# Completion waits on the GpSimd instruction stream around the second-layer weight residuals, in a hand-synchronised two-layer group-norm and attention kernel

A Trainium2 kernel in raw Bass, reviewed for correctness before it was run.

## The reference

~~~python
import numpy as np
import jax
import jax.numpy as jnp
def _softmax(x, axis=-1):
    return jax.nn.softmax(x, axis=axis)
def _gelu(x):
    return jax.nn.gelu(x, approximate=True)
def _silu(x):
    return jax.nn.silu(x)
def _sigmoid(x):
    return jax.nn.sigmoid(x)
def _layernorm(x, axis=-1, eps=1e-05):
    m = jnp.mean(x, axis=axis, keepdims=True)
    v = jnp.var(x, axis=axis, keepdims=True)
    return (x - m) / jnp.sqrt(v + eps)
def _scatter_add(tgt, idx, src, axis=0):
    return tgt.at[idx].add(src)
def _segment_sum(src, seg, n):
    return jax.ops.segment_sum(src, seg, n)
kernel_name = 'mk_conv_seq_d2_conv_nhwc256_r4_544317'
def setup_inputs(seed: int=0):
    np.random.seed(seed)
    _w = jnp.asarray
    def _rec_inputs():
        import jax
        import jax.numpy as jnp
        _gk = jax.random.key(seed)
        x = -0.0002928 + 1 * jax.random.normal(jax.random.fold_in(_gk, 1), (4, 16, 16, 64), jnp.float32)
        return x
    x = _rec_inputs()
    def _L0_conv_setup():
        import jax, jax.numpy as jnp
        import numpy as np
        N_GROUPS = 8
        N_HEADS = 4
        EPS = 1e-05
        def _group_norm(x, scale, bias):
            B, H, W, C = x.shape
            g = N_GROUPS
            xg = x.reshape(B, H, W, g, C // g)
            mean = xg.mean(axis=(1, 2, 4), keepdims=True)
            var = xg.var(axis=(1, 2, 4), keepdims=True)
            xn = ((xg - mean) * jax.lax.rsqrt(var + EPS)).reshape(B, H, W, C)
            return xn * scale + bias
        key = jax.random.key(seed)
        ks = jax.random.split(key, 4)
        B, H, W, C = (4, 16, 16, 64)
        x = jax.random.normal(ks[0], (B, H, W, C), dtype=jnp.float32)
        gn_scale = jnp.ones((C,), dtype=jnp.float32)
        gn_bias = jnp.zeros((C,), dtype=jnp.float32)
        w_qkv = jax.random.normal(ks[1], (C, 3 * C), dtype=jnp.float32) * C ** (-0.5)
        w_out = jax.random.normal(ks[2], (C, C), dtype=jnp.float32) * C ** (-0.5)
        b_out = jnp.zeros((C,), dtype=jnp.float32)
        return {'x': x, 'gn_scale': gn_scale, 'gn_bias': gn_bias, 'w_qkv': w_qkv, 'w_out': w_out, 'b_out': b_out}
    _L0_conv_all = _L0_conv_setup()
    _L0_conv_in = {k: v for k, v in _L0_conv_all.items() if k in ('gn_scale', 'gn_bias', 'w_qkv', 'w_out', 'b_out')}
    del _L0_conv_all
    def _L1_conv_setup():
        import jax, jax.numpy as jnp
        import numpy as np
        UNITS = 64
        GROUPS = 8
        EPS = 0.001
        def group_norm(x, gamma, beta, groups=GROUPS, eps=EPS):
            B, H, W, C = x.shape
            xg = x.reshape(B, H, W, groups, C // groups)
            mean = xg.mean(axis=(1, 2, 4), keepdims=True)
            var = xg.var(axis=(1, 2, 4), keepdims=True)
            xn = (xg - mean) * jax.lax.rsqrt(var + eps)
            xn = xn.reshape(B, H, W, C)
            return xn * gamma + beta
        key = jax.random.key(seed)
        ks = jax.random.split(key, 10)
        B, H, W, C = (4, 16, 16, UNITS)
        s = 1.0 / np.sqrt(C)
        x = jax.random.normal(ks[0], (B, H, W, C), dtype=jnp.float32)
        return {'x': x, 'gamma': jnp.ones((C,), jnp.float32), 'beta': jnp.zeros((C,), jnp.float32), 'Wq': jax.random.uniform(ks[1], (C, C), jnp.float32, -s, s), 'bq': jnp.zeros((C,), jnp.float32), 'Wk': jax.random.uniform(ks[2], (C, C), jnp.float32, -s, s), 'bk': jnp.zeros((C,), jnp.float32), 'Wv': jax.random.uniform(ks[3], (C, C), jnp.float32, -s, s), 'bv': jnp.zeros((C,), jnp.float32), 'Wp': jax.random.uniform(ks[4], (C, C), jnp.float32, -1e-05, 1e-05), 'bp': jnp.zeros((C,), jnp.float32)}
    _L1_conv_all = _L1_conv_setup()
    _L1_conv_in = {k: v for k, v in _L1_conv_all.items() if k in ('gamma', 'beta', 'Wq', 'bq', 'Wk', 'bk', 'Wv', 'bv', 'Wp', 'bp')}
    del _L1_conv_all
    return {'x': x, 'L0_conv_gn_scale': _L0_conv_in['gn_scale'], 'L0_conv_gn_bias': _L0_conv_in['gn_bias'], 'L0_conv_w_qkv': _L0_conv_in['w_qkv'], 'L0_conv_w_out': _L0_conv_in['w_out'], 'L0_conv_b_out': _L0_conv_in['b_out'], 'L1_conv_gamma': _L1_conv_in['gamma'], 'L1_conv_beta': _L1_conv_in['beta'], 'L1_conv_Wq': _L1_conv_in['Wq'], 'L1_conv_bq': _L1_conv_in['bq'], 'L1_conv_Wk': _L1_conv_in['Wk'], 'L1_conv_bk': _L1_conv_in['bk'], 'L1_conv_Wv': _L1_conv_in['Wv'], 'L1_conv_bv': _L1_conv_in['bv'], 'L1_conv_Wp': _L1_conv_in['Wp'], 'L1_conv_bp': _L1_conv_in['bp']}
def reference(x, L0_conv_gn_scale, L0_conv_gn_bias, L0_conv_w_qkv, L0_conv_w_out, L0_conv_b_out, L1_conv_gamma, L1_conv_beta, L1_conv_Wq, L1_conv_bq, L1_conv_Wk, L1_conv_bk, L1_conv_Wv, L1_conv_bv, L1_conv_Wp, L1_conv_bp):
    import jax
    import jax.numpy as jnp
    def _L0_conv_ref(x, gn_scale, gn_bias, w_qkv, w_out, b_out):
        import jax, jax.numpy as jnp
        import numpy as np
        N_GROUPS = 8
        N_HEADS = 4
        EPS = 1e-05
        def _group_norm(x, scale, bias):
            B, H, W, C = x.shape
            g = N_GROUPS
            xg = x.reshape(B, H, W, g, C // g)
            mean = xg.mean(axis=(1, 2, 4), keepdims=True)
            var = xg.var(axis=(1, 2, 4), keepdims=True)
            xn = ((xg - mean) * jax.lax.rsqrt(var + EPS)).reshape(B, H, W, C)
            return xn * scale + bias
        B, H, W, C = x.shape
        hd = C // N_HEADS
        scale = C ** (-0.5)
        xn = _group_norm(x, gn_scale, gn_bias)
        qkv = jnp.einsum('bhwc,cd->bhwd', xn, w_qkv)
        qkv = qkv.reshape(B, H * W, N_HEADS, 3 * hd)
        q, k, v = jnp.split(qkv, 3, axis=-1)
        atten = jnp.einsum('bihd,bjhd->bijh', q, k) * scale
        atten = jax.nn.softmax(atten, axis=2)
        res = jnp.einsum('bijh,bjhd->bihd', atten, v)
        res = res.reshape(B, H, W, C)
        res = jnp.einsum('bhwc,cd->bhwd', res, w_out) + b_out
        return res + xn
    def _L1_conv_ref(x, gamma, beta, Wq, bq, Wk, bk, Wv, bv, Wp, bp):
        import jax, jax.numpy as jnp
        import numpy as np
        UNITS = 64
        GROUPS = 8
        EPS = 0.001
        def group_norm(x, gamma, beta, groups=GROUPS, eps=EPS):
            B, H, W, C = x.shape
            xg = x.reshape(B, H, W, groups, C // groups)
            mean = xg.mean(axis=(1, 2, 4), keepdims=True)
            var = xg.var(axis=(1, 2, 4), keepdims=True)
            xn = (xg - mean) * jax.lax.rsqrt(var + eps)
            xn = xn.reshape(B, H, W, C)
            return xn * gamma + beta
        B, H, W, C = x.shape
        scale = jnp.float32(C) ** (-0.5)
        xn = group_norm(x, gamma, beta)
        n = H * W
        xf = xn.reshape(B, n, C)
        q = xf @ Wq + bq
        k = xf @ Wk + bk
        v = xf @ Wv + bv
        attn = jnp.einsum('bnc,bmc->bnm', q, k) * scale
        attn = jax.nn.softmax(attn, axis=-1)
        out = jnp.einsum('bnm,bmc->bnc', attn, v)
        out = out @ Wp + bp
        return xn + out.reshape(B, H, W, C)
    def _gn(v, G=32, eps=1e-05):
        B_, H_, W_, C_ = v.shape
        g = v.reshape(B_, H_, W_, G, C_ // G)
        m = jnp.mean(g, axis=(1, 2, 4), keepdims=True)
        s = jnp.var(g, axis=(1, 2, 4), keepdims=True)
        return ((g - m) / jnp.sqrt(s + eps)).reshape(v.shape)
    def _ln_c(v, eps=1e-06):
        m = jnp.mean(v, axis=-1, keepdims=True)
        s = jnp.var(v, axis=-1, keepdims=True)
        return (v - m) / jnp.sqrt(s + eps)
    def _ln_t(v, eps=1e-05):
        m = jnp.mean(v, axis=-1, keepdims=True)
        s = jnp.var(v, axis=-1, keepdims=True)
        return (v - m) / jnp.sqrt(s + eps)
    def _to_tokens(v):
        B_, H_, W_, C_ = v.shape
        return v.reshape(B_, H_ * W_, C_)
    def _from_tokens(t, like):
        return t.reshape(like.shape)
    x = _L0_conv_ref(x, L0_conv_gn_scale, L0_conv_gn_bias, L0_conv_w_qkv, L0_conv_w_out, L0_conv_b_out)
    x = _L1_conv_ref(x, L1_conv_gamma, L1_conv_beta, L1_conv_Wq, L1_conv_bq, L1_conv_Wk, L1_conv_bk, L1_conv_Wv, L1_conv_bv, L1_conv_Wp, L1_conv_bp)
    return x
_drawn_inputs = setup_inputs
def setup_inputs(seed=0):
    import zlib
    import numpy as np
    out = dict(_drawn_inputs(seed))
    spreads = {'L0_conv_gn_scale': (1.0, 0.2),
     'L0_conv_gn_bias': (0.0, 0.1),
     'L0_conv_b_out': (0.0, 0.1),
     'L1_conv_gamma': (1.0, 0.2),
     'L1_conv_beta': (0.0, 0.1),
     'L1_conv_bq': (0.0, 2.0),
     'L1_conv_bk': (0.0, 0.8),
     'L1_conv_bv': (0.0, 2.0),
     'L1_conv_bp': (0.0, 0.1)}
    factors = {'L1_conv_Wq': 64.0, 'L1_conv_Wk': 64.0, 'L1_conv_Wv': 64.0, 'L1_conv_Wp': 64.0}
    for name, (base, spread) in spreads.items():
        noise = np.random.default_rng([zlib.crc32(name.encode()), seed]).standard_normal(out[name].shape)
        drawn = base * np.exp(spread * noise) if base else spread * noise
        out[name] = jnp.asarray(drawn.astype(out[name].dtype))
    for name, factor in factors.items():
        out[name] = (out[name] * factor).astype(out[name].dtype)
    return out
~~~

## The kernel before

This version failed with a data race:

~~~text
RaceCondition: Serialization hazard (Pool instruction with Q7 core 0 writing SBUF partitions 64-79 then Pool instruction with Q7 core 4 writing SBUF partitions 64-79): the earlier instruction is Pool instruction #16 and engine Pool is only synchronized with Pool instructions through #13 when the current instruction issues; two Q7 cores both reading, or both writing, the same 16 SBUF partitions at the same time can corrupt data and hang the Pool engine (seen on trn2 hardware). Make the Pool engine wait for the earlier instruction's completion before it issues the current one.
Earlier instruction:
I-83 :  PL TensorTensor wait:S[xhi_ready]>=4 out=[dt.float32r@xs0_set+66304:[[1024, 64], [1, 256]]] in=[dt.float32@xn0_set+768:[[1024, 64], [1, 256]], dt.float32@xs0_set+768:[[1024, 64], [1, 256]]] op=AluOpType.subtract  update:S[xs_ready]++1
Current instruction:
I-85 :  PL TensorTensor wait:S[w1_hi]>=2 out=[dt.float32r@wq1_l_set:[[128, 128], [1, 128]]] in=[dt.float32@par_set+1040:[[1552, 128], [1, 128]], dt.float32@wq1_h_set:[[128, 128], [1, 128]]] op=AluOpType.subtract  update:S[w1_lo]++1
~~~

~~~python
from contextlib import ExitStack
import numpy as np
import concourse.bass as bass
from concourse import mybir
F32 = mybir.dt.float32
F32R = mybir.dt.float32r
ALU = mybir.AluOpType
ACT = mybir.ActivationFunctionType
AX_X = mybir.AxisListType.X
B, N, C = 4, 256, 64
HALF = 128
HEADS = 4
HD = C // HEADS
PAIRS = HEADS // 2
GROUPS = 8
SCALE = float(C) ** -0.5
EPS0, EPS1 = 1e-5, 1e-3
HW = 32
RING = 4
_cols = {}
_width = [0]
def _place(*names_and_widths):
    for name, width in names_and_widths:
        _cols[name] = (_width[0], _width[0] + width)
        _width[0] += width
    return _width[0]
END_A = _place(("ident", 128), ("group", C), ("vec", 16))
END_B = _place(("qk", 4 * 128), ("v0", C), ("ksub", 128))
WIDTH = _place(("out0", C), ("eye2", C), ("q1", 128), ("k1", 128), ("v1t", 128), ("p1", C), ("bp", C))
V_SCALE0, V_BIAS0, V_SCALE1, V_BIAS1, V_BQ, V_BK, V_BV, V_QMASK = range(8)
def tokens(dram):
    return dram.rearrange("b h w c -> b (h w) c").rearrange("b (p t) c -> p b (t c)", t=2)
def build(nc, x, params, out):
    with ExitStack() as ctx:
        def sb(name, shape, dt=F32):
            return ctx.enter_context(nc.sbuf_tensor(name, shape, dt))
        def sem(name):
            return ctx.enter_context(nc.semaphore(name))
        par = sb("par", [128, WIDTH])
        def P(name):
            a, z = _cols[name]
            return par[:, a:z]
        def V(i, rows=C):
            a = _cols["vec"][0] + i
            return par[0:rows, a:a + 1]
        xin = sb("xin", [128, B, HALF])
        wqk_h, wqk_l = sb("wqk_h", [128, 4, 128], F32R), sb("wqk_l", [128, 4, 128], F32R)
        wv0_h, wv0_l = sb("wv0_h", [128, C], F32R), sb("wv0_l", [128, C], F32R)
        wq1_h, wq1_l = sb("wq1_h", [128, 128], F32R), sb("wq1_l", [128, 128], F32R)
        wk1_h, wk1_l = sb("wk1_h", [128, 128], F32R), sb("wk1_l", [128, 128], F32R)
        wvn_h = sb("wvn_h", [128, 2, C], F32R)
        wvp_l = sb("wvp_l", [128, C], F32R)
        ident = sb("ident", [128, 128], F32R)
        ksub = sb("ksub", [128, 128], F32R)
        eye_y = sb("eye_y", [128, 2, C], F32R)
        row = sb("row", [1, C])
        ones_row = sb("ones_row", [1, 128])
        half = sb("half", [C, B])
        bn = sb("bn", [C, 2, B, 6])
        mv = sb("mv", [C, 2, B, 2])
        dev = sb("dev", [C, 2, B])
        spread = sb("spread", [C, 2, B])
        nmean = sb("nmean", [C, 2, B])
        var = sb("var", [C, 2, B])
        rstd = sb("rstd", [C, 2, B])
        sc = sb("sc", [C, 2, B])
        tb = sb("tb", [C, 2, B])
        xn0 = sb("xn0", [C, B, N])
        xs0 = sb("xs0", [128, B, N], F32R)
        qs = sb("qs", [128, B, PAIRS, N], F32R)
        ks = sb("ks", [128, B, PAIRS, N], F32R)
        v0 = sb("v0", [128, B, 2, HEADS, HW])
        nmax = sb("nmax", [128, B, HEADS, 2], F32R)
        pt = sb("pt", [128, B, HEADS, 2, N])
        ot = sb("ot", [128, B, N])
        rden = sb("rden", [128, B, 8])
        rn = sb("rn", [128, B, 8, 32])
        rt = sb("rt", [128, B, N])
        xn1 = sb("xn1", [C, B, N])
        xs1 = sb("xs1", [128, B, N], F32R)
        qs1 = sb("qs1", [128, B, N], F32R)
        kh1, kl1 = sb("kh1", [128, B, N], F32R), sb("kl1", [128, B, N], F32R)
        vn = sb("vn", [128, B, 2, 2, C + 1])
        nmax1 = sb("nmax1", [128, B, 2], F32R)
        pt1 = sb("pt1", [128, B, 2, N])
        rden1 = sb("rden1", [128, B, 2])
        res = sb("res", [128, B, 2, C])
        ring = [ctx.enter_context(nc.psum_tensor(f"ring{i}", [128, 2, N], F32)) for i in range(RING)]
        bank_q = ctx.enter_context(nc.psum_tensor("bank_q", [128, 512], F32))
        bank_k = ctx.enter_context(nc.psum_tensor("bank_k", [128, 512], F32))
        bank_y = ctx.enter_context(nc.psum_tensor("bank_y", [128, 512], F32))
        bank_o = ctx.enter_context(nc.psum_tensor("bank_o", [128, 512], F32))
        HOP = N
        x_in = [sem(f"x_in{i}") for i in range(2)]
        a_in, b_in, c_in = sem("a_in"), sem("b_in"), sem("c_in")
        out_sent = sem("out_sent")
        const_ready = sem("const_ready")
        w0_hi, w0_lo, w1_hi, w1_lo = sem("w0_hi"), sem("w0_lo"), sem("w1_hi"), sem("w1_lo")
        wvp_made, wvp_hi, wvp_ready = sem("wvp_made"), sem("wvp_hi"), sem("wvp_ready")
        xt_ready = sem("xt_ready")
        mean_ready, mean_hop = sem("mean_ready"), sem("mean_hop")
        spread_ready, spread_hop = sem("spread_ready"), sem("spread_hop")
        var_ready, rstd_ready = sem("var_ready"), sem("rstd_ready")
        tb_ready = sem("tb_ready")
        xn_ready, xhi_ready = sem("xn_ready"), sem("xhi_ready")
        xs_ready0, xs_ready = sem("xs_ready0"), sem("xs_ready")
        q_made, k_made, k_less, v_made = sem("q_made"), sem("k_made"), sem("k_less"), sem("v_made")
        q_hi, k_hi = sem("q_hi"), sem("k_hi")
        q_ready, k_ready, v_ready = sem("q_ready"), sem("k_ready"), sem("v_ready")
        s_made, s_max = sem("s_made"), sem("s_max")
        t_made, exp_done = sem("t_made"), sem("exp_done")
        pv_made, ot_ready, rt_ready, y_made = sem("pv_made"), sem("ot_ready"), sem("rt_ready"), sem("y_made")
        xn1_ready, xhi1_ready, xs1_ready = sem("xn1_ready"), sem("xhi1_ready"), sem("xs1_ready")
        q1_made, k1_made = sem("q1_made"), sem("k1_made")
        q1_hi, k1_hi, vn_ready = sem("q1_hi"), sem("k1_hi"), sem("vn_ready")
        q1_ready, k1_ready = sem("q1_ready"), sem("k1_ready")
        s1_made, s1_max = sem("s1_made"), sem("s1_max")
        t1_made, exp1_done, pv1_made = sem("t1_made"), sem("exp1_done"), sem("pv1_made")
        res_ready = sem("res_ready")
        dve_step = sem("dve_step")
        ROUNDS = range(-2, B + 2)
        def images(r):
            return [i if 0 <= i < B else None for i in (r, r + 1, r + 2, r - 1, r - 2)]
        ring_order, o_order = [("X", b) for b in range(B)], []
        q_order, k_order = [("WV", 0)], []
        for r in ROUNDS:
            b, n, m, l, k = images(r)
            for h in range(HEADS):
                ring_order += [("S", n, h)] * (n is not None) + [("T", b, h)] * (b is not None)
                ring_order += [("S1", k)] * (k is not None and h == 1) + [("T1", k)] * (k is not None and h == 3)
            o_order += [("PV1", k)] * (k is not None) + [("PV", b)] * (b is not None)
            q_order += [("QV1", l)] * (l is not None) + [("Q", m), ("V", m)] * (m is not None)
            k_order += [("K1", l)] * (l is not None) + [("K", m)] * (m is not None)
        read_by = {"X": xn_ready, "S": s_max, "T": exp_done, "S1": s1_max, "T1": exp1_done,
                   "WV": wvp_ready, "Q": q_ready, "V": v_ready, "QV1": q1_ready,
                   "K": k_ready, "K1": k1_ready, "PV": ot_ready, "PV1": res_ready}
        def bank(*key):
            return ring[ring_order.index(key) % RING]
        def wait_bank(pe, order, *key):
            i = order.index(key) - (RING if order is ring_order else 1)
            if i >= 0:
                kind, b, *h = order[i]
                pe.wait_ge(read_by[kind], b * HEADS + h[0] + 1 if h else b + 1)
        CHAINS = [(0, 0, 1), (0, 1, B)] + [(1, b, b + 1) for b in range(B)]
        block = ctx.enter_context(nc.Block())
        @block.sync
        def _(sp):
            sp.dma_start(xin[:, 0:1, :], tokens(x)[:, 0:1, :]).then_inc(x_in[0], 16)
            sp.dma_start(xin[:, 1:B, :], tokens(x)[:, 1:B, :]).then_inc(x_in[1], 16)
            sp.dma_start(par[:, END_B:WIDTH], params[:, END_B:WIDTH]).then_inc(c_in, 16)
            for b in range(B):
                sp.wait_ge(res_ready, b + 1)
                sp.dma_start(tokens(out)[:, b, :], res[:, b, :, :].rearrange("p t c -> p (t c)")).then_inc(out_sent, 16)
            sp.wait_ge(out_sent, 16 * B)
        @block.gpsimd
        def _(pool):
            nc.gpsimd.memset(half[:], -0.5).then_inc(const_ready, 1)
            nc.gpsimd.memset(ones_row[:], 1.0).then_inc(const_ready, 1)
            nc.gpsimd.memset(v0[:], 1.0).then_inc(const_ready, 1)
            nc.gpsimd.memset(rn[:, :, :, HD:HD + 1], 1.0).then_inc(const_ready, 1)
            nc.gpsimd.memset(rn[:, :, :, HD + 1:32], 0.0).then_inc(const_ready, 1)
            nc.gpsimd.memset(vn[:], 1.0).then_inc(const_ready, 1)
            def inverse_std(i):
                layer, a, z = CHAINS[i]
                pool.wait_ge(const_ready, 1)
                pool.wait_ge(var_ready, i + 1)
                nc.gpsimd.tensor_tensor(rstd[:, layer, a:z], var[:, layer, a:z], half[:, a:z],
                                        ALU.pow).then_inc(rstd_ready, 1)
            def x_lo(b):
                pool.wait_ge(xhi_ready, b + 1)
                nc.gpsimd.tensor_tensor(xs0[C:128, b, :], xn0[:, b, :], xs0[0:C, b, :].bitcast(F32),
                                        ALU.subtract).then_inc(xs_ready, 1)
            inverse_std(0)
            inverse_std(1)
            for b in range(1, B):
                x_lo(b)
            pool.wait_ge(w1_hi, 2)
            nc.gpsimd.tensor_tensor(wq1_l[:], P("q1"), wq1_h[:].bitcast(F32), ALU.subtract).then_inc(w1_lo, 1)
            nc.gpsimd.tensor_tensor(wk1_l[:], P("k1"), wk1_h[:].bitcast(F32), ALU.subtract).then_inc(w1_lo, 1)
            for b in range(B):
                inverse_std(2 + b)
        @block.scalar
        def _(act):
            act.dma_start(par[:, 0:END_A], params[:, 0:END_A]).then_inc(a_in, 16)
            act.dma_start(par[:, END_A:END_B], params[:, END_A:END_B]).then_inc(b_in, 16)
            def weights0_hi():
                act.wait_ge(b_in, 16)
                nc.scalar.copy(wqk_h[:], P("qk").rearrange("p (m c) -> p m c", m=4)).then_inc(w0_hi, 1)
                nc.scalar.copy(wv0_h[:], P("v0")).then_inc(w0_hi, 1)
            def constants():
                nc.scalar.copy(ksub[:], P("ksub")).then_inc(w0_hi, 1)
                nc.scalar.copy(ident[:], P("ident")).then_inc(w0_hi, 1)
            def weights1_hi():
                act.wait_ge(c_in, 16)
                nc.scalar.copy(wq1_h[:], P("q1")).then_inc(w1_hi, 1)
                nc.scalar.copy(wk1_h[:], P("k1")).then_inc(w1_hi, 1)
                nc.scalar.copy(wvn_h[:, 1, :], P("eye2")).then_inc(w1_hi, 1)
                nc.scalar.copy(eye_y[:, 0, :], P("eye2")).then_inc(w1_hi, 1)
                nc.scalar.copy(eye_y[:, 1, :], P("eye2")).then_inc(w1_hi, 1)
            def weights_vp():
                act.wait_ge(wvp_made, 1)
                nc.scalar.copy(wvn_h[:, 0, :], bank_q[:, N:N + C]).then_inc(wvp_hi, 1)
            def x_norm(b):
                act.wait_ge(tb_ready, 1 if b == 0 else 2)
                nc.scalar.activation(xn0[:, b, :], bank("X", b)[0:C, 0, :], ACT.Identity,
                                     bias=tb[:, 0, b:b + 1], scale=sc[:, 0, b:b + 1]).then_inc(xn_ready, 1)
                act.wait_ge(xn_ready, b + 1)
                nc.scalar.copy(xs0[0:C, b, :], xn0[:, b, :]).then_inc(xhi_ready, 1)
            def q_hi_(b):
                act.wait_ge(q_made, b + 1)
                nc.scalar.copy(qs[:, b, :, :], bank_q[:, :].rearrange("p (m n) -> p m n", m=PAIRS)).then_inc(q_hi, 1)
            def k_hi_(b):
                act.wait_ge(k_made, b + 1)
                nc.scalar.copy(ks[:, b, :, :], bank_k[:, :].rearrange("p (m n) -> p m n", m=PAIRS)).then_inc(k_hi, 1)
            def k_lo(b):
                act.wait_ge(k_less, b + 1)
                nc.scalar.copy(ks[:, b, :, :], bank_k[:, :].rearrange("p (m n) -> p m n", m=PAIRS)).then_inc(k_ready, 1)
            def v_copy(b):
                act.wait_ge(const_ready, 3)
                act.wait_ge(v_made, b + 1)
                nc.scalar.copy(v0[:, b, :, :, 0:HD],
                               bank_q[:, 0:2 * C].rearrange("p (t h d) -> p t h d", t=2, h=HEADS)).then_inc(v_ready, 1)
            def exp(b, h):
                act.wait_ge(t_made, HEADS * b + h + 1)
                nc.scalar.activation(pt[:, b, h, :, :], bank("T", b, h)[:, :, :], ACT.Exp,
                                     scale=SCALE).then_inc(exp_done, 1)
            def x_hi1(b):
                act.wait_ge(xn1_ready, b + 1)
                nc.scalar.copy(xs1[0:C, b, :], xn1[:, b, :]).then_inc(xhi1_ready, 1)
            def qkv_hi1(b):
                act.wait_ge(q1_made, b + 1)
                act.wait_ge(const_ready, 6)
                nc.scalar.activation(qs1[0:C, b, :], bank_q[0:C, 0:N], ACT.Identity, bias=V(V_BQ)).then_inc(q1_hi, 1)
                nc.scalar.copy(vn[:, b, :, :, 0:C],
                               bank_q[:, N:2 * N].rearrange("p (t g c) -> p t g c", t=2, g=2)).then_inc(vn_ready, 1)
                act.wait_ge(k1_made, b + 1)
                nc.scalar.activation(kh1[:, b, :], bank_k[:, 0:N], ACT.Identity, bias=V(V_BK, 128)).then_inc(k1_hi, 1)
            def exp1(b):
                act.wait_ge(t1_made, b + 1)
                nc.scalar.activation(pt1[:, b, :, :], bank("T1", b)[:, :, :], ACT.Exp, scale=SCALE).then_inc(exp1_done, 1)
            weights0_hi()
            x_norm(0)
            constants()
            for b in range(1, B):
                x_norm(b)
            weights1_hi()
            weights_vp()
            for r in ROUNDS:
                b, n, m, l, k = images(r)
                if b is not None:
                    exp(b, 0)
                    exp(b, 1)
                if l is not None:
                    x_hi1(l)
                if b is not None:
                    exp(b, 2)
                if l is not None:
                    qkv_hi1(l)
                if b is not None:
                    exp(b, 3)
                if k is not None:
                    exp1(k)
                if m is not None:
                    q_hi_(m)
                    k_hi_(m)
                    v_copy(m)
                    k_lo(m)
        @block.vector
        def _(dve):
            steps = [0]
            def then(ins):
                ins.then_inc(dve_step, 1)
                steps[0] += 1
                dve.wait_ge(dve_step, steps[0])
            def channel_stats(i, tiles, made, counts):
                layer, a, z = CHAINS[i]
                for b in range(a, z):
                    dve.wait_ge(made, counts[b - a])
                    then(nc.vector.bn_stats(bn[:, layer, b, :], tiles[b - a]))
                    ins = nc.vector.bn_aggr(mv[:, layer, b, :], bn[:, layer, b, :])
                ins.then_inc(mean_ready, 1)
                dve.wait_ge(mean_ready, i + 1)
            def group_spread(i):
                layer, a, z = CHAINS[i]
                s = (slice(None), layer, slice(a, z))
                mean = mv[:, layer, a:z, 0]
                dve.wait_ge(mean_hop, i + 1)
                then(nc.vector.tensor_tensor(dev[s], mean, bank_y[0:C, HOP + a:HOP + z], ALU.subtract))
                then(nc.vector.tensor_tensor(spread[s], dev[s], dev[s], ALU.mult))
                nc.vector.tensor_tensor(spread[s], spread[s], mv[:, layer, a:z, 1], ALU.add).then_inc(spread_ready, 1)
                nc.vector.tensor_tensor(nmean[s], dev[s], mean, ALU.subtract)
            def group_var(i):
                layer, a, z = CHAINS[i]
                dve.wait_ge(spread_hop, i + 1)
                nc.vector.tensor_scalar(var[:, layer, a:z], bank_y[0:C, HOP + a:HOP + z], (EPS0, EPS1)[layer], None,
                                        ALU.add).then_inc(var_ready, 1)
            def scale_shift(i):
                layer, a, z = CHAINS[i]
                s = (slice(None), layer, slice(a, z))
                dve.wait_ge(rstd_ready, i + 1)
                then(nc.vector.tensor_scalar(sc[s], rstd[s], V((V_SCALE0, V_SCALE1)[layer]), None, ALU.mult))
                then(nc.vector.tensor_tensor(tb[s], nmean[s], sc[s], ALU.mult))
                nc.vector.tensor_scalar(tb[s], tb[s], V((V_BIAS0, V_BIAS1)[layer]), None, ALU.add).then_inc(tb_ready, 1)
            def x_lo0():
                dve.wait_ge(xhi_ready, 1)
                nc.vector.tensor_tensor(xs0[C:128, 0, :], xn0[:, 0, :], xs0[0:C, 0, :].bitcast(F32),
                                        ALU.subtract).then_inc(xs_ready0, 1)
            def weights0_lo():
                dve.wait_ge(w0_hi, 2)
                nc.vector.tensor_tensor(wqk_l[:], P("qk").rearrange("p (m c) -> p m c", m=4),
                                        wqk_h[:].bitcast(F32), ALU.subtract).then_inc(w0_lo, 1)
                nc.vector.tensor_tensor(wv0_l[:], P("v0"), wv0_h[:].bitcast(F32), ALU.subtract).then_inc(w0_lo, 1)
            def weights_vp_lo():
                dve.wait_ge(wvp_hi, 1)
                nc.vector.tensor_tensor(wvp_l[:], bank_q[:, N:N + C], wvn_h[:, 0, :].bitcast(F32), ALU.subtract)
                nc.vector.tensor_tensor(row[:], bank_q[0:1, 384:384 + C], P("bp")[0:1, :], ALU.add).then_inc(wvp_ready, 1)
            def q_lo(b):
                dve.wait_ge(q_hi, b + 1)
                nc.vector.scalar_tensor_tensor(qs[:, b, :, :], qs[:, b, :, :].bitcast(F32), V(V_QMASK, 128),
                                               bank_q[:, :].rearrange("p (m n) -> p m n", m=PAIRS),
                                               ALU.mult, ALU.add).then_inc(q_ready, 1)
            def smax(b, h):
                dve.wait_ge(s_made, HEADS * b + h + 1)
                nc.vector.tensor_reduce(nmax[:, b, h, :], bank("S", b, h)[:, :, :], AX_X, ALU.max,
                                        negate=True).then_inc(s_max, 1)
            def norm_out(b):
                dve.wait_ge(pv_made, b + 1)
                nc.vector.transpose(ot[:, b, :], bank_o[:, 0:N]).then_inc(ot_ready, 1)
                dve.wait_ge(ot_ready, b + 1)
                blocks = ot[:, b, :].rearrange("p (k r) -> p k r", r=32)
                then(nc.vector.reciprocal(rden[:, b, :], blocks[:, :, HD]))
                dve.wait_ge(const_ready, 5)
                then(nc.vector.tensor_tensor(rn[:, b, :, 0:HD], blocks[:, :, 0:HD],
                                             rden[:, b, :].unsqueeze(2).broadcast_to([128, 8, HD]), ALU.mult))
                nc.vector.transpose(rt[:, b, :], rn[:, b, :, :].rearrange("p k r -> p (k r)")).then_inc(rt_ready, 1)
            def x_norm1(b):
                dve.wait_ge(tb_ready, 3 + b)
                nc.vector.tensor_scalar(xn1[:, b, :], bank_y[0:C, 0:N], sc[:, 1, b:b + 1], tb[:, 1, b:b + 1],
                                        ALU.mult, ALU.add).then_inc(xn1_ready, 1)
            def x_lo1(b):
                dve.wait_ge(xhi1_ready, b + 1)
                nc.vector.tensor_tensor(xs1[C:128, b, :], xn1[:, b, :], xs1[0:C, b, :].bitcast(F32),
                                        ALU.subtract).then_inc(xs1_ready, 1)
            def qk_lo1(b):
                dve.wait_ge(q1_hi, b + 1)
                dve.wait_ge(vn_ready, b + 1)
                nc.vector.scalar_tensor_tensor(qs1[C:128, b, :], bank_q[0:C, 0:N], V(V_BQ), qs1[0:C, b, :].bitcast(F32),
                                               ALU.add, ALU.subtract).then_inc(q1_ready, 1)
                dve.wait_ge(k1_hi, b + 1)
                nc.vector.scalar_tensor_tensor(kl1[:, b, :], bank_k[:, 0:N], V(V_BK, 128), kh1[:, b, :].bitcast(F32),
                                               ALU.add, ALU.subtract).then_inc(k1_ready, 1)
            def smax1(b):
                dve.wait_ge(s1_made, b + 1)
                nc.vector.tensor_reduce(nmax1[:, b, :], bank("S1", b)[:, :, :], AX_X, ALU.max,
                                        negate=True).then_inc(s1_max, 1)
            def final(b):
                dve.wait_ge(pv1_made, b + 1)
                o1 = bank_o[:, 0:2 * (C + 1)].rearrange("p (t c) -> p t c", t=2)
                then(nc.vector.reciprocal(rden1[:, b, :], o1[:, :, C]))
                for t in range(2):
                    ins = nc.vector.scalar_tensor_tensor(res[:, b, t, :], o1[:, t, 0:C], rden1[:, b, t:t + 1],
                                                         vn[:, b, t, 1, 0:C], ALU.mult, ALU.add)
                ins.then_inc(res_ready, 1)
            def stats0(i):
                _, a, z = CHAINS[i]
                channel_stats(i, [bank("X", b)[0:C, 0, :] for b in range(a, z)], xt_ready, [b + 1 for b in range(a, z)])
            stats0(0)
            group_spread(0)
            dve.wait_ge(a_in, 16)
            group_var(0)
            scale_shift(0)
            stats0(1)
            x_lo0()
            weights0_lo()
            group_spread(1)
            group_var(1)
            scale_shift(1)
            weights_vp_lo()
            for r in ROUNDS:
                b, n, m, l, k = images(r)
                if l is not None:
                    channel_stats(2 + l, [bank_y[0:C, 0:N]], y_made, [l + 1])
                if n is not None:
                    smax(n, 0)
                if l is not None:
                    group_spread(2 + l)
                if n is not None:
                    smax(n, 1)
                if l is not None:
                    group_var(2 + l)
                if k is not None:
                    smax1(k)
                if l is not None:
                    scale_shift(2 + l)
                    x_norm1(l)
                if n is not None:
                    smax(n, 2)
                if l is not None:
                    x_lo1(l)
                if n is not None:
                    smax(n, 3)
                if k is not None:
                    final(k)
                if l is not None:
                    qk_lo1(l)
                if b is not None:
                    norm_out(b)
                if m is not None:
                    q_lo(m)
        @block.tensor
        def _(pe):
            def x_transpose(b):
                pe.wait_ge(x_in[min(b, 1)], 16)
                for t in range(2):
                    mm = pe.transpose(bank("X", b)[0:C, 0, t * HALF:(t + 1) * HALF], xin[:, b, C * t:C * (t + 1)],
                                      P("ident"))
                mm.then_inc(xt_ready, 1)
            def hop(i, what):
                layer, a, z = CHAINS[i]
                src, ready, done = {"mean": (mv[:, layer, a:z, 0], mean_ready, mean_hop),
                                    "spread": (spread[:, layer, a:z], spread_ready, spread_hop)}[what]
                pe.wait_ge(ready, i + 1)
                pe.matmul(bank_y[0:C, HOP + a:HOP + z], P("group")[0:C, :], src, start=True, stop=True).then_inc(done, 1)
            def q_and_k(b):
                pe.wait_ge(w0_lo, 1)
                if b == 0:
                    pe.wait_ge(xs_ready0, 1)
                else:
                    pe.wait_ge(xs_ready, b)
                for dst, first, made, order, kind in ((bank_q, 0, q_made, q_order, "Q"), (bank_k, 2, k_made, k_order, "K")):
                    wait_bank(pe, order, kind, b)
                    for p in range(PAIRS):
                        o = dst[:, p * N:(p + 1) * N]
                        pe.matmul(o, wqk_h[:, first + p, :], xs0[:, b, :], start=(p == 0), stop=False, skip_group_check=True)
                        mm = pe.matmul(o, wqk_l[:, first + p, :], xs0[:, b, :], start=False, stop=True, skip_group_check=True)
                    mm.then_inc(made, 1)
            def k_minus_hi(b):
                pe.wait_ge(k_hi, b + 1)
                pe.wait_ge(w0_hi, 4)
                pe.matmul(bank_k[:, :], ksub[:, :], ks[:, b, :, :].rearrange("p m n -> p (m n)"),
                          start=False, stop=True, skip_group_check=True).then_inc(k_less, 1)
            def v(b):
                pe.wait_ge(w0_lo, 2)
                wait_bank(pe, q_order, "V", b)
                for t in range(2):
                    o = bank_q[:, t * C:(t + 1) * C]
                    x_t = xs0[:, b, t * HALF:(t + 1) * HALF]
                    pe.matmul(o, x_t, wv0_h[:, :], start=True, stop=False)
                    mm = pe.matmul(o, x_t, wv0_l[:, :], start=False, stop=True)
                mm.then_inc(v_made, 1)
            def rows(h):
                return slice(64 * (h % 2), 64 * (h % 2) + 64)
            def scores(b, h):
                pe.wait_ge(q_ready, b + 1)
                pe.wait_ge(k_ready, b + 1)
                wait_bank(pe, ring_order, "S", b, h)
                for t in range(2):
                    mm = pe.matmul(bank("S", b, h)[:, t, :], qs[rows(h), b, h // 2, t * HALF:(t + 1) * HALF],
                                   ks[rows(h), b, h // 2, :], start=True, stop=True)
                mm.then_inc(s_made, 1)
            def minus_max(o, nm):
                for t in range(2):
                    pe.matmul(o[:, :, t * HALF:(t + 1) * HALF], nm[:, t:t + 1].broadcast_to([128, 128]),
                              ident[:, :].unsqueeze(1).broadcast_to([128, 2, 128]),
                              start=(t == 0), stop=False, skip_group_check=True)
            def scores_t(b, h):
                pe.wait_ge(s_max, HEADS * b + h + 1)
                wait_bank(pe, ring_order, "T", b, h)
                o = bank("T", b, h)
                minus_max(o, nmax[:, b, h, :])
                for t in range(2):
                    mm = pe.matmul(o[:, t, :], ks[rows(h), b, h // 2, t * HALF:(t + 1) * HALF],
                                   qs[rows(h), b, h // 2, :], start=False, stop=(t == 1), skip_group_check=True)
                mm.then_inc(t_made, 1)
            def pv(b):
                pe.wait_ge(v_ready, b + 1)
                pe.wait_ge(exp_done, HEADS * (b + 1))
                wait_bank(pe, o_order, "PV", b)
                for t in range(2):
                    for h in range(HEADS):
                        mm = pe.matmul(bank_o[HW * h:HW * (h + 1), 0:N], v0[:, b, t, h, :], pt[:, b, h, t, :],
                                       start=(t == 0), stop=(t == 1))
                mm.then_inc(pv_made, 1)
            def y(b):
                pe.wait_ge(w1_hi, 5)
                if b >= 1:
                    pe.wait_ge(xn1_ready, b)
                pe.matmul(bank_y[:, 0:N], eye_y[:, :, :].rearrange("p a c -> p (a c)"), xs0[:, b, :],
                          start=True, stop=False, skip_group_check=True)
                pe.wait_ge(rt_ready, b + 1)
                pe.matmul(bank_y[0:C, 0:N], P("out0"), rt[:, b, :], start=False, stop=True,
                          skip_group_check=True).then_inc(y_made, 1)
            def qkv1(b):
                pe.wait_ge(w1_lo, 2)
                pe.wait_ge(const_ready, 2)
                pe.wait_ge(wvp_ready, 1)
                pe.wait_ge(xs1_ready, b + 1)
                wait_bank(pe, q_order, "QV1", b)
                for t in range(2):
                    x_t = xs1[:, b, t * HALF:(t + 1) * HALF]
                    o = bank_q[:, N + t * 2 * C:N + (t + 1) * 2 * C]
                    pe.matmul(o, x_t, wvn_h[:, :, :].rearrange("p g c -> p (g c)"), start=True, stop=False)
                    pe.matmul(o[:, 0:C], x_t, wvp_l[:, :], start=False, stop=False)
                    pe.matmul(o[:, C:2 * C], ones_row[0:1, :], row[0:1, :], start=False, stop=True)
                pe.matmul(bank_q[:, 0:N], wq1_h[:, :], xs1[:, b, :], start=True, stop=False)
                pe.matmul(bank_q[:, 0:N], wq1_l[:, :], xs1[:, b, :], start=False, stop=True).then_inc(q1_made, 1)
                wait_bank(pe, k_order, "K1", b)
                pe.matmul(bank_k[:, 0:N], wk1_h[:, :], xs1[:, b, :], start=True, stop=False)
                pe.matmul(bank_k[:, 0:N], wk1_l[:, :], xs1[:, b, :], start=False, stop=True).then_inc(k1_made, 1)
            def scores1(b):
                pe.wait_ge(q1_ready, b + 1)
                pe.wait_ge(k1_ready, b + 1)
                wait_bank(pe, ring_order, "S1", b)
                for t in range(2):
                    o, q_t = bank("S1", b)[:, t, :], qs1[:, b, t * HALF:(t + 1) * HALF]
                    pe.matmul(o, q_t, kh1[:, b, :], start=True, stop=False)
                    mm = pe.matmul(o, q_t, kl1[:, b, :], start=False, stop=True)
                mm.then_inc(s1_made, 1)
            def scores1_t(b):
                pe.wait_ge(s1_max, b + 1)
                wait_bank(pe, ring_order, "T1", b)
                o = bank("T1", b)
                minus_max(o, nmax1[:, b, :])
                for t in range(2):
                    for part in (kh1, kl1):
                        mm = pe.matmul(o[:, t, :], part[:, b, t * HALF:(t + 1) * HALF], qs1[:, b, :],
                                       start=False, stop=(t == 1 and part is kl1), skip_group_check=True)
                mm.then_inc(t1_made, 1)
            def pv1(b):
                pe.wait_ge(vn_ready, b + 1)
                pe.wait_ge(exp1_done, b + 1)
                wait_bank(pe, o_order, "PV1", b)
                for t in range(2):
                    o = bank_o[:, t * (C + 1):(t + 1) * (C + 1)]
                    for j in range(2):
                        mm = pe.matmul(o, pt1[:, b, j, t * HALF:(t + 1) * HALF], vn[:, b, j, 0, :],
                                       start=(j == 0), stop=(j == 1))
                mm.then_inc(pv1_made, 1)
            pe.wait_ge(a_in, 16)
            x_transpose(0)
            hop(0, "mean")
            for b in range(1, B):
                x_transpose(b)
            hop(0, "spread")
            pe.wait_ge(c_in, 16)
            pe.matmul(bank_q[:, N:N + C], P("v1t")[0:C, :], P("p1")[0:C, :], start=True, stop=True)
            pe.matmul(bank_q[0:1, 384:384 + C], V(V_BV), P("p1")[0:C, :], start=True, stop=True).then_inc(wvp_made, 1)
            hop(1, "mean")
            hop(1, "spread")
            for r in ROUNDS:
                b, n, m, l, k = images(r)
                if l is not None:
                    hop(2 + l, "mean")
                for h in range(HEADS):
                    if n is not None:
                        scores(n, h)
                    if b is not None:
                        scores_t(b, h)
                    if l is not None and h == 0:
                        hop(2 + l, "spread")
                    if k is not None and h == 1:
                        scores1(k)
                    if k is not None and h == 3:
                        scores1_t(k)
                if l is not None:
                    qkv1(l)
                if k is not None:
                    pv1(k)
                if b is not None:
                    pv(b)
                if m is not None:
                    q_and_k(m)
                    k_minus_hi(m)
                    v(m)
                if b is not None:
                    y(b)
def kernel(x, L0_conv_gn_scale, L0_conv_gn_bias, L0_conv_w_qkv, L0_conv_w_out, L0_conv_b_out,
           L1_conv_gamma, L1_conv_beta, L1_conv_Wq, L1_conv_bq, L1_conv_Wk, L1_conv_bk,
           L1_conv_Wv, L1_conv_bv, L1_conv_Wp, L1_conv_bp):
    import concourse.bacc as bacc
    from concourse.bass_utils import run_bass_kernel_spmd
    params = np.zeros((128, WIDTH), np.float32)
    def put(name, value, rows=slice(0, 128)):
        a, z = _cols[name]
        params[rows, a:z] = value
    def twice(w):
        return np.concatenate([w, w], axis=0)
    put("ident", np.eye(128))
    size = C // GROUPS
    put("group", np.kron(np.eye(GROUPS), np.full((size, size), 1.0 / size)), slice(0, C))
    for i, vec in ((V_SCALE0, L0_conv_gn_scale), (V_BIAS0, L0_conv_gn_bias),
                   (V_SCALE1, L1_conv_gamma), (V_BIAS1, L1_conv_beta), (V_BQ, L1_conv_bq),
                   (V_BK, L1_conv_bk), (V_BV, L1_conv_bv)):
        params[:, _cols["vec"][0] + i] = twice(np.asarray(vec))
    part = np.arange(128) % 64 // HD
    params[:, _cols["vec"][0] + V_QMASK] = np.where(part >= 2, -1.0, 0.0)
    put("ksub", np.diag(np.where(part % 2 == 1, -1.0, 0.0)))
    qkv = np.asarray(L0_conv_w_qkv).reshape(C, HEADS, 3, HD)
    stacks = [np.repeat(qkv[:, 2 * p:2 * p + 2, i, None, :], 4, axis=2).reshape(C, 128)
              for i in range(2) for p in range(PAIRS)]
    put("qk", twice(np.concatenate(stacks, axis=1)))
    put("v0", twice(qkv[:, :, 2, :].reshape(C, C)))
    w_out = np.zeros((HEADS, 32, C), np.float32)
    w_out[:, 0:HD, :] = np.asarray(L0_conv_w_out).reshape(HEADS, HD, C)
    w_out[0, HD, :] = np.asarray(L0_conv_b_out)
    put("out0", w_out.reshape(128, C))
    for name, w in (("q1", L1_conv_Wq), ("k1", L1_conv_Wk)):
        put(name, np.tile(np.asarray(w), (2, 2)))
    put("eye2", twice(np.eye(C)))
    put("v1t", np.tile(np.asarray(L1_conv_Wv).T, (2, 2)))
    put("p1", twice(np.asarray(L1_conv_Wp)))
    put("bp", np.asarray(L1_conv_bp)[None, :], slice(0, 1))
    arrays = {"x_dram": np.ascontiguousarray(x), "params_dram": params}
    nc = bacc.Bacc("TRN2", target_bir_lowering=False, num_devices=1)
    ins = [nc.dram_tensor(n, a.shape, mybir.dt.from_np(a.dtype), kind="ExternalInput").ap() for n, a in arrays.items()]
    out = nc.dram_tensor("out_0_dram", (B, 16, 16, C), F32, kind="ExternalOutput").ap()
    build(nc, ins[0], ins[1], out)
    return run_bass_kernel_spmd(nc, [arrays], core_ids=[0]).results[0]["out_0_dram"]
~~~

## The change

The kernel runs two group-norm plus self-attention layers over four images in raw Bass, with every cross-engine order written as a semaphore. The previous version let the GpSimd weight residuals start while the last `x_lo` could still be writing partitions 64-127 from other Q7 cores. This version makes the Pool engine wait for its own `xs_ready` increments before `wq1_l`. It then waits for `w1_lo` before the remaining `inverse_std` calls.

~~~diff
--- before.py
+++ after.py
@@ -174,10 +174,12 @@
             inverse_std(1)
             for b in range(1, B):
                 x_lo(b)
             pool.wait_ge(w1_hi, 2)
+            pool.wait_ge(xs_ready, B - 1)
             nc.gpsimd.tensor_tensor(wq1_l[:], P("q1"), wq1_h[:].bitcast(F32), ALU.subtract).then_inc(w1_lo, 1)
             nc.gpsimd.tensor_tensor(wk1_l[:], P("k1"), wk1_h[:].bitcast(F32), ALU.subtract).then_inc(w1_lo, 1)
+            pool.wait_ge(w1_lo, 2)
             for b in range(B):
                 inverse_std(2 + b)
         @block.scalar
         def _(act):
~~~

## The check

The check is the build for the chip, then a run in the instruction-level simulator with its race detector on. The run must end, and the outputs must be finite and agree with the reference within bounds. The ways it can end:

A. it passes
B. a data race: two accesses to the same memory (SBUF, PSUM or DRAM) that nothing orders, a PSUM bank conflict among them
C. a semaphore race: a wait that different increments can meet, or an increment or clear that is not ordered with a wait and can change what the wait sees
D. deadlock or hang: instructions wait on each other for ever, whether the build finds the cycle, the simulator stops, or the run times out
E. NaN or inf turns up in an output or on the way
F. wrong values: finite, but they differ from the reference by more than the check allows
G. a read of memory that was never written or still holds another tile's data, or an access out of bounds
H. the build refuses the kernel: no space, an operand or instruction that the hardware rules do not allow, or a check of the builder such as low-precision accumulation
I. the chip stops the program with an error

## The review, before the run

**Pool stream (the changed code).** The order is six memsets, `inverse_std(0)` and `(1)`, `x_lo(1..3)`, `wq1_l`, `wk1_l`, and four `inverse_std` calls.
- `x_lo` reads partitions 0-63 and writes 64-127, so core 0 writes 64-79. The 128-partition instructions write 64-79 with core 4.
- The mapping therefore changes twice. The first change is memsets to `x_lo(1)`. It is ordered by `xhi_ready >= 2`, which depends on `tb_ready` 2, `rstd_ready` 2 and the completion of `inverse_std(1)`. The old report agrees: Pool was synchronised through #13.
- The second change is `x_lo(3)` to `wq1_l`. `xs_ready` receives exactly three increments (b = 1, 2, 3), and `pool.wait_ge(xs_ready, B - 1)` asks for 3.
- `wq1_l` and `wk1_l` share one mapping. `inverse_std` on partitions 0-63 uses cores 0-3 in their own slices, and it now also follows `w1_lo >= 2`, which has two increments.

**New waits and deadlock.** Both waits are met by Pool instructions already issued. `w1_hi >= 2` needs ACT to finish `x_norm(1..3)`, and `x_norm` needs nothing later from Pool. The third `inverse_std` is not needed until round 1.

**Code the earlier run may not have reached.**
- Ring banks: `ring_order` has 44 entries and PE issues them in that order. Each waits for the reader of entry i-4. In round 2, T(2,3) is entry 32 and needs S1(0), entry 28; `smax1(0)` precedes it on DVE. T1(0), entry 33, needs S(3,2), entry 29, read by `smax(3,2)`. No cycle appears.
- `bank_q`: the order is WV, Q0, V0, Q1, V1, Q2, V2, QV1(0), Q3, V3, QV1(1..3). Each waits on its predecessor's last reader. `q1_ready` covers the ACT read too, because `qk_lo1` waits on `q1_hi` and `vn_ready`.
- `bank_k`: `k_minus_hi` waits for `k_hi`, and the next writer waits for `k_ready` or `k1_ready`.
- `bank_y`: each hop follows the DVE read of the bank through `mean_ready` or `spread_ready`. `y(b)` waits for `xn1_ready >= b`. `y(0)` follows `group_var(1)` through `q_ready`.
- `bank_o`: PV and PV1 alternate through `ot_ready` and `res_ready`. In round 2, `final(0)` needs `pv1(0)`, then `exp1(0)`, then `qkv_hi1(1)`, then `qkv1(1)`. None of these needs a later DVE step.

**Accumulation bits.** The Trainium skill's PSUM page says a first matmul clears bits over the whole bank in the quadrants it writes. In `q_and_k`, `start=(p == 0)` lets pair 1 overwrite on clear bits. `minus_max` does the same for its second half. In `pv`, each head owns one quadrant. In `v`, `pv1` and `qkv1`, a later start follows finished sums only.

**Same-engine dependencies.** DVE chains use `then` or a round trip. `nmean` has no increment of its own, but the later `var_ready` chain covers it. ACT's `xn0` to `xs0` copy waits on `xn_ready`. ACT has no direct `a_in` wait, but `tb_ready` implies it.

**Initialisation.** `rn` columns 0:16, 16 and 17:32 are all written before the transpose. `v0` and `vn` get their ones columns first, guarded by `const_ready` 3 and 6. Image-indexed buffers are never reused.

**Layout and numerics.** Column t*128+p is token 2p+t on load and store. The Q and K parts yield all four hi/lo products. Rounding the negated maximum cancels between numerator and denominator. `row` adds `bv @ Wp + bp`, valid because the weights sum to one. Layer-1 scores are large, but the splits keep nearly fp32 precision and the attention branch is small beside `xn`.

**Least trusted place.** `qkv1` updates the two halves of one accumulation group with separate matmuls, and only the second carries `stop=True`, without `skip_group_check`. A column-granular checker could object; at bank-and-quadrant granularity it is legal. Next comes the sharp layer-1 softmax.

Chances: A 0.77, B 0.08, C 0.02, D 0.02, E 0.01, F 0.05, G 0.02, H 0.02, I 0.01.

Forecast: A

## The result

The version passed the check.

## Why

**The reported hazard.** The old report decides where the danger was. Its earlier instruction reads `xn0_set+768`. One image is 256 columns, so this is image 3, written by `x_lo(3)`. Its output covers 64 rows from partition 64, while its inputs are `xn0[:, b, :]` and `xs0[0:C, b, :]` on partitions 0-63. Core 0 therefore writes partitions 64-79. The later instruction is `wq1_l` on all 128 partitions, where core 4 writes 64-79.

The Trainium skill's GPSIMD page says program order does not hold the eight cores together. The old `pool.wait_ge(w1_hi, 2)` waits for ACT copies, and none of those waits for `x_lo`.

**The repair.** `pool.wait_ge(xs_ready, B - 1)` waits on increments attached to the `x_lo` instructions themselves. The loop `for b in range(1, B)` gives three, and image 0 counts on `xs_ready0`, so 3 means all three have completed.
- `B` in place of `B - 1` would wait for a fourth increment that no line makes. `w1_lo` would stay at 0 and `qkv1` would stop.
- `B - 2` would leave `x_lo(3)` unordered again.
- The same wait placed after `wq1_l` would leave the reported pair as it was.

None of these three is run.

**The second wait.** `pool.wait_ge(w1_lo, 2)` has its two increments from the two weight instructions just above it, so it cannot block for ever. Its necessity is not shown. `inverse_std` works on partitions 0-63 for input and output, which is the same core mapping as the weight residuals. Within this passing version `wq1_l` and `wk1_l` follow each other with no wait between them, and so do the `x_lo` writes as far as their own completion goes. A version with the first wait alone was not run.

**The earlier mapping change.** The 128-partition memsets precede `x_lo(1)`, which waits for `xhi_ready` 2. That follows `tb_ready` 2 and `rstd_ready` 2, hence `inverse_std(1)`. The first report named a later pair, and the new run raised nothing here.

**Ring banks.** Four X entries, 32 S and T entries and eight layer-1 entries make 44. In round 2, T(2,3) is entry 32 and needs entry 28, S1(0). `smax1(k)` stands in DVE order before `smax(n, 2)`, so that reader is reached.

**Single banks.** From b = 1 on, `bank_y` is reused by `y(b)` only after `pe.wait_ge(xn1_ready, b)`. `wait_bank` holds each entry of `q_order`, `k_order` and `o_order` after the first until the previous entry's reader has finished; `k_minus_hi` adds to its own K entry after `k_hi`.

**Accumulation.** `start=(p == 0)` in `q_and_k` clears each bank's written-bits once per image. A start on pair 1 as well would clear pair 0's bits, and the later `k_minus_hi`, with `start=False`, would then overwrite pair 0's columns. In `qkv1` the group split over two column halves was accepted by build and run.

**Not settled.** The pass says the outputs are within the bounds, not how near to them. It also does not say whether every other wait is needed.

## On a chip

The simulator pass gives no chip run, so real timing is open, along with the accuracy of the `Exp` table and of the Pool `pow`. The Trainium skill's ScalarE page reports `exp` errors of up to 165 ULP measured on trn2 over [1, 2), and 187 ULP computed from the tables over [-10, 10]; for `pow` and for float32r products nothing is shown. The order of `x_lo(3)` before `wq1_l` rests on a completion semaphore in the code, which is the form the GPSIMD page asks for; the order of the memsets before `x_lo(1)` rests on the completion of the later `inverse_std(1)`.

## The review in hindsight

The forecast was right. The deciding step was to work out which core writes partitions 64-79 in each kind of Pool instruction, and then to count `xs_ready`: "exactly three increments (b = 1, 2, 3)" against a wait for 3. That closed both the race and the fear of a wait that can never be met.

One step was thinner than it reads. "The old report agrees: Pool was synchronised through #13" takes #13 to be `inverse_std(1)` without counting. The offset 768 fixes #16 as `x_lo(3)`, and the printed line carries its `xhi_ready` wait inside the instruction, so three instructions back is `inverse_std(1)` provided the numbers skip nothing. The step was right; the count was not shown.

The review also did not say outright that the second new wait has no mapping change to guard, although its list of two mapping changes and its remark that `inverse_std` uses cores 0-3 "in their own slices" imply it. The place it trusted least, the split group in `qkv1`, turned out to be accepted.

## What to carry to other kernels

When a GpSimd instruction reads one set of partitions and writes another, work out which core reads and which core writes each group of 16 partitions. Then look for every other Pool instruction, adjacent or not, in which a different core also reads, or also writes, the same 16 partitions. Order such a pair by an explicit drain, or by the completion semaphore of the earlier instruction or of a later GpSimd compute instruction ahead of the second, since program order does not imply it, and another engine's progress does not either unless its chain of waits includes such a completion. Count that semaphore's increments, because one made on a different semaphore for the first trip changes the right number.
